# A change to a kernel

A Trainium2 kernel in raw Bass. Each change is traced through the code before it is run; then its result is given, and at the end why.

## The inputs

The reference program's inputs, by name, type and shape:

~~~text
x: float32 [4, 512, 512]
cond_2048: float32 [4, 512]
L0_attn_wq: float32 [512, 512]
L0_attn_wk: float32 [128, 512]
L0_attn_wv: float32 [128, 512]
L0_attn_wo: float32 [512, 512]
L0_cond2_W_ih: float32 [512, 1536]
L0_cond2_W_hh: float32 [512, 1536]
L0_cond2_b_ih: float32 [1536]
L0_cond2_b_hh: float32 [1536]
L0_ffn_gate_w: float32 [16, 512]
L0_ffn_w1: bfloat16 [16, 352, 512]
L0_ffn_w2: bfloat16 [16, 512, 352]
L0_ffn_w3: bfloat16 [16, 352, 512]
L0_ffn_sw1: bfloat16 [704, 512]
L0_ffn_sw2: bfloat16 [512, 704]
L0_ffn_sw3: bfloat16 [704, 512]
~~~

## The kernel

This version passes the check below. Parts that the changes do not touch are left out, as marked.

~~~python
from contextlib import ExitStack
import concourse.bass as bass
from concourse import mybir
P = 128
B, S, D = 4, 512, 512
NKV, G, HD = 8, 4, 16
E, TOPI, SI = 16, 352, 704
KT = D // P
ST = S // P
QT = NKV * G // 4
M3 = 3 * D // P
TB = 64
NBLK = S // TB
TOK = B * TB
SCH = -(-SI // P)
NCH = SCH + E * TOPI // P
NWG = (NCH - SCH) // 2
# ... lines 18 to 20 left out
QS = 2.0 ** -4
CREDIT = 1
COLS, HALFC = 32, 16
GIS = 4
HIDS, W2S = 10, 12
UP, DOWN = 8, 4
# ... lines 27 to 32 left out
def build(nc, a):
    with ExitStack() as ctx:
        def keep(name, shape, dt):
            return ctx.enter_context(nc.sbuf_tensor(name, shape, dt))
        ps = ctx.enter_context(nc.psum_tensor("ps", [P, 8, 512], F32))
        x2T = keep("x2T", [P, KT, B, S], F32)
        whh = keep("whh", [P, 2, KT, 3 * D], F16)
        wih = keep("wih", [P, 2, M3, KT, P], F16)
        bias = keep("bias", [P, 2, M3], F32)
# ... lines 42 to 47 left out
def attention(nc, a, ps, x2T, whh, wih, bias, spare, h):
    with ExitStack() as ctx:
        def sb(name, shape, dt):
            return ctx.enter_context(nc.sbuf_tensor(name, shape, dt))
        def sem(name):
            return ctx.enter_context(nc.semaphore(name))
        stage = sb("stage", [P, M3 * D], F32)
# ... lines 55 to 58 left out
        sums = sb("sums", [P, 8], F32)
        wsc = sb("wsc", [P, 4], F32)
        cs = sb("cs", [P, 2], F32)
        ones = sb("ones", [P, P], F32)
# ... lines 63 to 65 left out
        cst = sb("cst", [P, 8], F32)
# ... lines 67 to 71 left out
        qd = sb("qd", [P, 2, S], F16)
        share = sb("share", [P, ST * 4], F32)
        qq = sb("qq", [P, 2, QT, S], F16)
        va = sb("va", [P, 2, ST, NKV, 2 * HD], F32)
        mx = sb("mx", [P, ST, QT * 4], F32)
        nm = sb("nm", [P, ST, 4, QT * 4], F16)
        nmT = sb("nmT", [P, S], F16)
        ident = sb("ident", [P, P], F16)
        pairW = spare[:, 0:4 * S].bitcast(F16).rearrange("p (w k s) -> p w k s", w=2, k=KT)
        pairX = spare[:, 4 * S:8 * S].bitcast(F16).rearrange("p (w k s) -> p w k s", w=2, k=KT)
        gi0 = spare[:, 0:M3 * B * TB].rearrange("p (m b t) -> p m b t", m=M3, b=B)
        x2s = pairU[:].rearrange("p w k s -> p (w k s)")[:, 0:2 * KT * B * TB].rearrange("p (w k b t) -> p w k b t", w=2, k=KT, b=B)
        turned_out = dist[:, 0].rearrange("p (i r) -> p i r", r=32)
        scaled = dist[:, 1, 0:S // 2].rearrange("p (i r) -> p i r", r=HD)
        halves = dist[:, 2, 0:S // 2].bitcast(F16).rearrange("p (i w r) -> p i w r", w=2, r=HD)
        parts = stage[:, 4 * S:].rearrange("p (n s) -> p n s", n=8)
# ... lines 88 to 101 stand in the diff
        u_done, u_hi, u_lo = sem("u_done"), sem("u_hi"), sem("u_lo")
# ... lines 103 to 109 stand in the diff
        o_done, x2_done, x2s_hi, x2s_lo = sem("o_done"), sem("x2_done"), sem("x2s_hi"), sem("x2s_lo")
# ... lines 111 to 118 stand in the diff
                eng.wait_ge(sem, count)
# ... lines 120 to 125 stand in the diff
        def _(sp):
            def load_grid(b):
                need(sp, hat_abs, b * KT)
                sp.dma_start(grid[:], a["cond"][b:b + 1].to_broadcast([P, D])).then_inc(grid_in, 16)
            def load_x(b):
                sp.dma_start(x2T[:, :, b, :], a["xT"][b].rearrange("(k p) s -> p k s", p=P)).then_inc(x_in[b], 16)
            load_grid(0)
            sp.dma_start(cst[:], a["cst"]).then_inc(cst_in, 16)
            load_x(0)
            sp.dma_start(st_wk, a["wk"].rearrange("p k n -> p (k n)")).then_inc(wk_in, 16)
            sp.dma_start(st_wv, a["wv"].rearrange("p k n -> p (k n)")).then_inc(wv_in, 16)
            sp.dma_start(st_wq, a["wq"].rearrange("p k n -> p (k n)")).then_inc(wq_in, 16)
            for dst, src in ((negR, a["negR"]), (maskR, a["maskR"]), (sel, a["sel"]), (ident, a["ident"]), (bias, a["bias"])):
                sp.dma_start(dst[:], src).then_inc(const_in, 16)
            load_x(1)
# ... lines 141 to 160 stand in the diff
            nc.gpsimd.memset(ones[:], 1.0).then_inc(ones_set, 1)
            nc.gpsimd.memset(va[:], 1.0).then_inc(ones_set, 1)
            def next_grid(b):
                pool.wait_ge(grid_in, 16 * (b + 1))
                nc.gpsimd.tensor_scalar(grid[:], grid[:], 1.0, 0.5, ALU.add, ALU.mult).then_inc(grid_step, 1)
                pool.wait_ge(grid_step, 2 * b + 1)
                nc.gpsimd.tensor_scalar(grid[:], grid[:], float(D - 1), 0.0, ALU.mult, ALU.max).then_inc(grid_step, 1)
                pool.wait_ge(grid_step, 2 * b + 2)
                nc.gpsimd.tensor_scalar(grid[:], grid[:], float(D - 1), None, ALU.min).then_inc(grid_done, 1)
            def hat_low(b):
                pool.wait_ge(hat_hi, b + 1)
                nc.gpsimd.tensor_tensor(pairW[:, 1], dist[:], pairW[:, 0], ALU.subtract).then_inc(hat_lo, 1)
# ... lines 173 to 184 stand in the diff
                    nc.gpsimd.tensor_tensor(pairU[:, 1, n], parts[:, n], pairU[:, 0, n], ALU.subtract).then_inc(u_lo, 1)
            def x2(b):
                for n in range(KT):
                    pool.wait_ge(o_cp, b * KT + n + 1)
                    nc.gpsimd.tensor_tensor(x2T[:, n, b, :], parts[:, 4 + n], x2T[:, n, b, :], ALU.add).then_inc(x2_done, 1)
            def k_low(b):
# ... lines 191 to 221 stand in the diff
                        nc.gpsimd.tensor_tensor(x2s[:, 1, k, 0:B - 1], x2T[:, k, 0:B - 1, 0:TB], x2s[:, 0, k, 0:B - 1],
                                                ALU.subtract).then_inc(x2s_lo, 1)
        @block.scalar
        def _(act):
            def x_high(b):
                act.wait_ge(x_in[b], 16)
                need(act, u_done, b * KT)
                nc.scalar.copy(pairX[:, 0], x2T[:, :, b, :]).then_inc(x_hi, 1)
            def hat_part(b, k):
                act.wait_ge(grid_done, b + 1)
                need(act, hat_lo, b)
                need(act, on_split, (b - 2) * QT)
                nc.scalar.activation(dist[:, k], grid[:], ACT.Abs, bias=cst[:, k:k + 1]).then_inc(hat_abs, 1)
            def hat_end(b):
                act.wait_ge(hat_abs, (b + 1) * KT)
                nc.scalar.activation(dist[:], dist[:], ACT.Relu, bias=1.0, scale=-1.0).then_inc(hat_done, 1)
            def hat_high(b):
                act.wait_ge(hat_done, b + 1)
                need(act, u_done, b * KT)
                nc.scalar.copy(pairW[:, 0], dist[:]).then_inc(hat_hi, 1)
            def sign(dst, src, arrived):
                act.wait_ge(arrived, 16)
                nc.scalar.activation(dst, src, ACT.Sign).then_inc(signed, 1)
            def u_high(b):
                for n in range(KT):
                    act.wait_ge(u_done, b * KT + n + 1)
                    nc.scalar.copy(pairU[:, 0, n], ps[:, 6 + n % 2, :]).then_inc(u_hi, 1)
# ... lines 249 to 256 left out
            def u_parts(b):
                for n in range(KT):
                    act.wait_ge(u_done, b * KT + n + 1)
                    nc.scalar.copy(pairU[:, 0, n], ps[:, 6 + n % 2, :]).then_inc(u_hi, 1)
                    nc.scalar.copy(parts[:, n], ps[:, 6 + n % 2, :]).then_inc(u_cp, 1)
            def o_parts(b):
                for n in range(KT):
                    if b >= 0:
                        act.wait_ge(o_done, b * KT + n + 1)
                        act.wait_ge(cs_ready, 1)
                        nc.scalar.activation(parts[:, 4 + n], ps[:, 6 + n % 2, :], ACT.Identity, scale=cs[:, 1:2]).then_inc(o_cp, 1)
                    next_hat(b + 3, n)
            def kv_parts(b):
                for n in range(2):
                    act.wait_ge(k_done, b * 2 + n + 1)
                    act.wait_ge(u_lo, b * KT + n + 1)
                    nc.scalar.activation(kq[:, b % 2, 0, n], ps[:, 6 + n, :], ACT.Copy, scale=QS).then_inc(k_hi, 1)
                    nc.scalar.activation(parts[:, n], ps[:, 6 + n, :], ACT.Copy, scale=QS).then_inc(k_cp, 1)
                    next_hat(b + 1, KT + n)
                for n in range(2):
# ... lines 277 to 290 stand in the diff
                    nc.scalar.activation(kq[:, b % 2, 0, n], ps[:, 6 + n, :], ACT.Copy, scale=QS).then_inc(k_hi, 1)
                for n in range(2):
                    act.wait_ge(v_done, b * 2 + n + 1)
                    nc.scalar.copy(va[:, b % 2, 2 * n:2 * n + 2, :, 0:HD],
                                   ps[:, 6 + n, 0:2 * P].rearrange("p (t k d) -> p t k d", t=2, k=NKV)).then_inc(v_out, 1)
            def q_twice(b):
# ... lines 297 to 305 stand in the diff
                                         ACT.Identity, bias=bias[:, 0, m:m + 1]).then_inc(gi_done, 1)
            act.wait_ge(ones_set, 1)
            nc.scalar.activation(sums[:, 7:8], ones[:, 0:1], ACT.Abs).then_inc(primed, 1)
            act.wait_ge(cst_in, 16)
            for k in range(KT):
                hat_part(0, k)
            hat_end(0)
            hat_high(0)
# ... lines 314 to 369 stand in the diff
            def link(ins):
                steps[0] += 1
                ins.then_inc(dve_step, 1)
                dve.wait_ge(dve_step, steps[0])
            def u_low(b, n):
                dve.wait_ge(u_done, b * KT + n + 1)
                dve.wait_ge(u_hi, b * KT + n + 1)
                nc.vector.tensor_tensor(pairU[:, 1, n], ps[:, 6 + n % 2, :], pairU[:, 0, n], ALU.subtract).then_inc(u_lo, 1)
            def x2(b, n):
                dve.wait_ge(o_done, b * KT + n + 1)
                nc.vector.scalar_tensor_tensor(out=x2T[:, n, b, :], in0=ps[:, 6 + n % 2, :], scalar=cs[:, 1:2],
                                               in1=x2T[:, n, b, :], op0=ALU.mult, op1=ALU.add).then_inc(x2_done, 1)
            def k_low(b, n):
                dve.wait_ge(k_done, b * 2 + n + 1)
                dve.wait_ge(k_hi, b * 2 + n + 1)
# ... lines 385 to 394 stand in the diff
            def scales():
                dve.wait_ge(total, 1)
                link(nc.vector.tensor_reduce(wsc[:, 3:4], ps[:, 6, 3:7], AX.X, ALU.add))
                link(nc.vector.tensor_scalar(wsc[:, 3:4], wsc[:, 3:4], 1.0 / (2 * D * D), 1e-5, ALU.mult, ALU.max))
                for n, count in enumerate((2 * D * D, 2 * P * D, P * D)):
                    link(nc.vector.tensor_scalar(wsc[:, n:n + 1], ps[:, 6, n:n + 1], 1.0 / count, 1e-5, ALU.mult, ALU.max))
                link(nc.vector.tensor_tensor(cs[:, 0:1], wsc[:, 0:1], wsc[:, 1:2], ALU.mult))
                link(nc.vector.tensor_scalar(cs[:, 0:1], cs[:, 0:1], HD ** -0.5 / (QS * QS), None, ALU.mult))
                link(nc.vector.tensor_tensor(cs[:, 1:2], wsc[:, 2:3], wsc[:, 3:4], ALU.mult))
                dve.sem_inc(cs_ready, 1)
            dve.wait_ge(grid_in, 16)
            link(nc.vector.tensor_scalar(grid[:], grid[:], 1.0, 0.5, ALU.add, ALU.mult))
            link(nc.vector.tensor_scalar(grid[:], grid[:], float(D - 1), 0.0, ALU.mult, ALU.max))
            nc.vector.tensor_scalar(grid[:], grid[:], float(D - 1), None, ALU.min).then_inc(grid_done, 1)
# ... lines 409 to 412 left out
            nc.vector.tensor_tensor(pairX[:, 1], x2T[:, :, 0, :], pairX[:, 0], ALU.subtract).then_inc(x_lo, 1)
            dve.wait_ge(hat_hi, 1)
            nc.vector.tensor_tensor(pairW[:, 1], dist[:], pairW[:, 0], ALU.subtract).then_inc(hat_lo, 1)
            weigh(st_wk, sums[:, 1:2], wk_in)
            weigh(st_wv, sums[:, 2:3], wv_in)
            for n in range(KT):
                u_low(0, n)
                if n == 1:
                    weigh(st_wq, sums[:, 0:1], wq_in)
            for n in range(2):
                k_low(0, n)
# ... lines 424 to 430 stand in the diff
                for i in range(NP):
                    g, half = divmod(i, 2)
                    tile, st = divmod(g, ST)
                    h0 = 4 * tile + 2 * half
# ... lines 435 to 440 stand in the diff
                dve.wait_ge(nm_turned, b + 1)
                nc.vector.tensor_copy(nmT[:], ps[:, 6, 0:S // 2].bitcast(F16)).then_inc(nmT_done, 1)
                if b + 2 < B:
# ... lines 444 to 452 stand in the diff
                    link(nc.vector.tensor_copy(halves[:, :, 0], scaled))
                    link(nc.vector.tensor_tensor(halves[:, :, 1], scaled, halves[:, :, 0], ALU.subtract))
                    nc.vector.transpose(pairO[:, t].rearrange("p (i r) -> p i r", r=32),
                                        halves.rearrange("p i w r -> p i (w r)")).then_inc(on_split, 1)
            for n in range(KT):
                x2(B - 1, n)
            dve.wait_ge(x2s_hi, 2)
            nc.vector.tensor_tensor(x2s[:, 1, :, B - 1], x2T[:, :, B - 1, 0:TB], x2s[:, 0, :, B - 1], ALU.subtract).then_inc(x2s_lo, 1)
        @block.tensor
# ... lines 462 to 474 stand in the diff
                    out = claim(x2_done if b == B - 1 else o_cp, b * KT + n + 1)
                    for t in range(QT):
                        mm = pe.matmul(out, sgo[:, t, n * P:(n + 1) * P], pairO[:, t], start=(t == 0), stop=(t == QT - 1),
                                       skip_group_check=True)
                        if t == QT - 1:
                            mm.then_inc(o_done, 1)
                        yield
            def interpolate(b):
                pe.wait_ge(x_lo, b + 1)
                pe.wait_ge(hat_lo, b + 1)
                for n in range(KT):
                    out = claim(u_cp, (b - 1) * KT + n + 1) if b else claim(u_lo, n + 1)
                    for k in range(KT):
                        for w in range(2):
                            for x in range(2):
                                mm = pe.matmul(out, pairW[:, w, k, n * P:(n + 1) * P], pairX[:, x, k],
                                               start=(k + w + x == 0), stop=(k == KT - 1 and w + x == 2), skip_group_check=True)
# ... lines 492 to 501 stand in the diff
                        for u in range(2):
                            mm = pe.matmul(out, sgk[:, k, n], pairU[:, u, k], start=(k + u == 0), stop=(k == KT - 1 and u == 1),
                                           skip_group_check=True)
                            if k == KT - 1 and u == 1:
                                mm.then_inc(k_done, 1)
                            yield
                for n in range(2):
                    out = claim(v_out, b * 2 + n + 1)
                    for t in range(2):
                        at = (2 * n + t) * P
                        for k in range(KT):
                            for u in range(2):
                                mm = pe.matmul(out[:, t * P:(t + 1) * P], pairU[:, u, k, at:at + P], sgv[:, k],
                                               start=(t + k + u == 0), stop=(k == KT - 1 and u == 1), skip_group_check=True)
# ... lines 516 to 523 stand in the diff
                                           skip_group_check=True)
# ... lines 525 to 537 stand in the diff
                                mm = pe.matmul(out[:, 0:(last - first) * TB], wih[:, w, m, k], x2s[:, x, k, first:last].rearrange("p b t -> p (b t)"),
                                               start=(k + w + x == 0), stop=(k == KT - 1 and w + x == 2), skip_group_check=True)
                                if k == KT - 1 and w + x == 2:
                                    mm.then_inc(g_done, 1)
                                yield
            def beside_scores(b):
                if b + 1 < B:
# ... lines 545 to 557 stand in the diff
                for kk in range(2):
                    for j in range(4):
                        r = slice(32 * j, 32 * j + 32)
                        pe.matmul(ps[:, bank_of(n, j), 0:(st + 1) * P], qq[r, b % 2, tile, at], kq[r, b % 2, kk, tile % 2, 0:(st + 1) * P],
                                  start=(kk == 0), stop=False, skip_group_check=True)
                for c in range(4):
                    for j in range(4):
                        r = slice(32 * j, 32 * j + 32)
                        mm = pe.matmul(ps[:, bank_of(n, j), st * P + 32 * c:(st + 1) * P], negR[r, c], maskR[r, 0, c, 32 * c:P],
                                       start=False, stop=(c == 3), skip_group_check=True)
                        if c == 3 and j % 2:
                            mm.then_inc(s_full, 1)
            def weights_turned(b, g):
                tile, tt = divmod(g, ST)
# ... lines 572 to 575 left out
                for kk in range(2):
                    for j in range(4):
                        r = slice(32 * j, 32 * j + 32)
                        pe.matmul(ps[:, bank_of(n, j), tt * P:S], kq[r, b % 2, kk, tile % 2, at], qq[r, b % 2, tile, tt * P:S],
                                  start=(kk == 0), stop=False, skip_group_check=True)
                for j in range(4):
                    r = slice(32 * j, 32 * j + 32)
                    pe.matmul(ps[:, bank_of(n, j), tt * P:S], sel[r, tile], nmT[r, tt * P:S], start=False, stop=False,
                              skip_group_check=True)
                for c in range(4):
                    for j in range(4):
                        r = slice(32 * j, 32 * j + 32)
                        mm = pe.matmul(ps[:, bank_of(n, j), tt * P:tt * P + 32 * c + 32], negR[r, c], maskR[r, 1, c, 0:32 * c + 32],
                                       start=False, stop=(c == 3), skip_group_check=True)
                        if c == 3 and j % 2:
                            mm.then_inc(s_full, 1)
# ... lines 592 to 628 stand in the diff
                    mm = pe.transpose(ps[:, 6, st * 64:(st + 1) * 64].bitcast(F16), nm[:, st].rearrange("p j h -> p (j h)"), ident[:])
                mm.then_inc(nm_turned, 1)
                pe.wait_ge(nmT_done, b + 1)
                for g in range(NG):
# ... lines 633 to 644 stand in the diff
        def sb(name, shape, dt):
            return ctx.enter_context(nc.sbuf_tensor(name, shape, dt))
        def sem(name):
            return ctx.enter_context(nc.semaphore(name))
        gi1 = sb("gi1", [P, M3, B, TB], F32)
        gi = (spare[:, 0:M3 * B * TB].rearrange("p (m b t) -> p m b t", m=M3, b=B), gi1[:])
# ... lines 651 to 687 left out
        first = sb("first", [P, 2], F32)
# ... lines 689 to 691 left out
        xs_hi, xs_lo, g_done, g_out = sem("xs_hi"), sem("xs_lo"), sem("g_done2"), sem("g_out")
# ... lines 693 to 708 left out
        RB, ZB, NB, WB, YB = 0, 1, 2, 4, 5
        UB = (3, 7)
# ... lines 711 to 713 left out
        def need(eng, sem, count):
            if count > 0:
                eng.wait_ge(sem, count)
# ... lines 717 to 725 left out
        TURN, RESULT, EXPERTS = 7, 9, 10
# ... lines 727 to 732 left out
        LATE = sum(LEFT)
        def gated(i):
            return sum(1 for at in GATE if at <= i)
        UPS = [3, 10, 16, 22, 29, 34, 40, 46, 53, 60]
        DOWNS = [0] * EXPERTS
        for i in range(EXPERTS, TB):
# ... lines 739 to 741 left out
            total = UP * NCH - UPS[EXPERTS - 1] + DOWN * NCH - LATE + NWG - 1
# ... lines 743 to 751 left out
        def _(sp):
            for dst, src in ((gwf[:], a["gate"]), (ne[:], a["ne"]), (identf[:], a["identf"]), (owner[:], a["owner"])):
                sp.dma_start(dst, src).then_inc(init_in, 16)
            def send_gates(j):
                sp.wait_ge(g_out, j + 1)
                sp.dma_start(gi_dram[1 + j // M3, :, j % M3], gis[:, j % GIS].rearrange("p b t -> p (b t)")).then_inc(gi_sent[j % GIS], 16)
# ... lines 758 to 784 left out
        def _(pool):
# ... lines 786 to 849 left out
        def _(act):
# ... lines 851 to 856 left out
            def gates_out(j):
                act.wait_ge(g_done, j + 1)
                m = j % M3
                if j < M3:
                    out = gi1[:, m]
                else:
                    need(act, gi_sent[j % GIS], (j - M3) // GIS * 16)
                    out = gis[:, j % GIS]
                nc.scalar.activation(out, ps[:, YB + j % 2, 0:TOK].rearrange("p (b t) -> p b t", b=B), ACT.Identity,
                                     bias=bias[:, 0, m:m + 1]).then_inc(g_out, 1)
# ... lines 867 to 943 left out
        def _(dve):
# ... lines 945 to 1077 left out
        def _(pe):
            def scan_step(g):
                pe.wait_ge(h_ready, g + 1)
                for gate, (bank, done) in enumerate(((RB, r_done), (ZB, z_done), (NB, n_done))):
                    for k in range(KT):
                        for s in range(2):
                            for j in range(P // COLS):
                                at = gate * D + j * P
                                mm = pe.matmul(ps[j * COLS:(j + 1) * COLS, bank, 0:P], hcur[:, k], whh[:, s, k, at:at + P],
                                               start=(k + s == 0), stop=(k == KT - 1 and s == 1), skip_group_check=True)
                    mm.then_inc(done, 1)
            def later_gates():
                for j in range(GATES):
                    q, m = divmod(j, M3)
                    need(pe, g_out, j - 1)
                    for k in range(KT):
                        pe.wait_ge(xs_lo, q * KT + k + 1)
                        for w in range(2):
                            for x in range(2):
                                mm = pe.matmul(ps[:, YB + j % 2, 0:TOK], wih[:, w, m, k], xs[:, q % 2, x, k].rearrange("p b t -> p (b t)"),
# ... lines 1098 to 1101 left out
            def weigh(f, p):
# ... lines 1103 to 1106 left out
                for c in range(2):
                    mm = pe.matmul(ps[:, WB, c * TOK:(c + 1) * TOK], owner[:, 2 * p + c], dwT[:],
                                   start=(c == 0), stop=True, skip_group_check=True)
                mm.then_inc(weighed, 1)
            def up(f, c):
# ... lines 1112 to 1114 left out
                for w in range(2):
                    for k in range(KT):
                        for s in range(2):
                            mm = pe.matmul(ps[:, UB[u], w * TOK:(w + 1) * TOK], w13[:, u, w, k],
# ... lines 1119 to 1123 left out
            def down(f, c):
# ... lines 1125 to 1129 left out
                for d in range(KT):
                    for s in range(2):
                        mm = pe.matmul(ps[:, YB + d // 2, (d % 2) * TOK:(d % 2 + 1) * TOK], w2[:, n % W2S, d * P:(d + 1) * P],
# ... lines 1133 to 1146 left out
            def logits(f):
# ... lines 1148 to 1154 left out
                for t in range(2):
                    for k in range(KT):
                        for s in range(2):
                            mm = pe.matmul(ps[:, WB, t * 2 * E:(t + 1) * 2 * E],
# ... lines 1159 to 1162 left out
            def turn_weights(f):
                pe.wait_ge(routed, f + 1)
                for t in range(2):
                    mm = pe.transpose(ps[0:E, WB, (t + 1) * P:(t + 2) * P], left[:, t], identf[:])
# ... lines 1167 to 1202 left out
def kernel(x, cond_2048, L0_attn_wq, L0_attn_wk, L0_attn_wv, L0_attn_wo, L0_cond2_W_ih, L0_cond2_W_hh,
# ... lines 1204 to 1232 left out
    cst = np.zeros((P, 8), np.float32)
# ... lines 1234 to 1261 left out
~~~

## The check

Each version is built for the chip and then run in the instruction-level simulator with its race detector on. The run must end, and the outputs must be finite and agree with the reference within bounds. A version can fail by a data race, a semaphore race, a deadlock, NaN or inf, wrong values, a read of memory that it has not written, or a refusal by the build. The simulator fills memory that was never written with NaN and refuses most reads of bytes that still belong to an earlier tile.

## Change 1, to the kernel above

~~~diff
--- before.py
+++ after.py
@@ -88,14 +88,13 @@
         prob = stage[:, 4 * S:].rearrange("p (g j s) -> p g j s", g=2, j=4)
         st_wq, st_wk, st_wv = stage[:, 0:8 * S], stage[:, 8 * S:10 * S], stage[:, 10 * S:11 * S]
         st_wo = x2T[:, :, 2:4, :].rearrange("p k b s -> p k (b s)")
-        st_wih = stage[:, 0:KT * D].rearrange("p (k m) -> p k m", k=KT)
+        st_piece = stage[:, 0:KT * D].rearrange("p (k m) -> p k m", k=KT)
         cst_in, const_in, grid_in, h_in = sem("cst_in"), sem("const_in"), sem("grid_in"), sem("h_in")
         x_in = [sem("x_in%d" % b) for b in range(B)]
-        wk_in, wv_in, wq_in, wo_in, wih_in, whh_in = (
-            sem("wk_in"), sem("wv_in"), sem("wq_in"), sem("wo_in"), sem("wih_in"), sem("whh_in"))
+        wk_in, wv_in, wq_in, wo_in = sem("wk_in"), sem("wv_in"), sem("wq_in"), sem("wo_in")
         signed, summed, total, cs_ready = sem("signed"), sem("summed"), sem("total"), sem("cs_ready")
         ones_set, bias_ready = sem("ones_set"), sem("bias_ready")
-        wih_hi, wih_lo, whh_hi, whh_lo = sem("wih_hi"), sem("wih_lo"), sem("whh_hi"), sem("whh_lo")
+        piece_in, piece_hi, piece_lo = sem("piece_in"), sem("piece_hi"), sem("piece_lo")
         grid_done, grid_step = sem("grid_done"), sem("grid_step")
         hat_abs, hat_done, hat_hi, hat_lo = sem("hat_abs"), sem("hat_done"), sem("hat_hi"), sem("hat_lo")
         x_hi, x_lo = sem("x_hi"), sem("x_lo")
@@ -103,7 +102,7 @@
         k_done, k_hi, k_lo = sem("k_done"), sem("k_hi"), sem("k_lo")
         v_done, v_out = sem("v_done"), sem("v_out")
         q_done, q_dup, q_out = sem("q_done"), sem("q_dup"), sem("q_out")
-        u_cp, k_cp, q_cp, o_cp = sem("u_cp"), sem("k_cp"), sem("q_cp"), sem("o_cp")
+        u_cp, k_cp, o_cp = sem("u_cp"), sem("k_cp"), sem("o_cp")
         s_full, max_done, exp_done, pv_done = sem("s_full"), sem("max_done"), sem("exp_done"), sem("pv_done")
         nm_done, nm_turned, nmT_done = sem("nm_done"), sem("nm_turned"), sem("nmT_done")
         dve_step, pv_read, on_split, primed = sem("dve_step"), sem("pv_read"), sem("on_split"), sem("primed")
@@ -111,8 +110,13 @@
         g_done, gi_done = sem("g_done"), sem("gi_done")
         NG = QT * ST
         NP = 2 * NG
-        QUOTA = ([4, 5, 6, 7] * 8, [4, 6, 7, 9] * 8, [4, 6, 7, 9] * 8,
-                 [0] * 6 + [8] * 4 + [0] * 3 + [10] * 19)
+        QUOTA = ([3, 3, 4, 4] * 8, [3, 4, 5, 6] * 8, [3, 4, 5, 6] * 8,
+                 [0] * 4 + [3, 3, 3, 3] * 7)
+        HEADS_QUOTA = ([4, 4, 0, 0] * 8, [4, 4, 0, 0] * 8, [4, 4, 0, 0] * 8, [6, 6, 4, 0] * 8)
+        EARLY = 4
+        SCALES_AT = 2 + next(g for g in range(QT * ST) if sum(QUOTA[0][:g + 1]) > 4 * KT * KT)
+        PIECES = 2 * 3
+        PER_STAGE = 2
         block = ctx.enter_context(nc.Block())
         def need(eng, sem, count):
             if count > 0:
@@ -120,6 +124,12 @@
         def pair(n):
             at = 2 * (n % 3)
             return ps[:, at:at + 2, :]
+        def halves_of(n):
+            if n < 3:
+                return whh[:, 0, :, n * D:(n + 1) * D], whh[:, 1, :, n * D:(n + 1) * D], st_piece
+            m = slice((n - 3) * KT, (n - 2) * KT)
+            return (wih[:, 0, m].rearrange("p m k c -> p k m c"), wih[:, 1, m].rearrange("p m k c -> p k m c"),
+                    st_piece.rearrange("p k (m c) -> p k m c", m=KT))
         def bank_of(n, j):
             return 2 * ((n + j // 2) % 3) + j % 2
         @block.sync
@@ -141,20 +151,23 @@
             load_grid(1)
             sp.dma_start(st_wo, a["wo"].rearrange("p (k t) n -> p k (t n)", k=KT)).then_inc(wo_in, 16)
             sp.dma_start(h[:], a["h0"]).then_inc(h_in, 16)
+            def load_piece(n):
+                src, gate = ("W_hh", n) if n < 3 else ("W_ih", n - 3)
+                need(sp, piece_lo, n)
+                sp.dma_start(st_piece, a[src][:, :, gate * D:(gate + 1) * D]).then_inc(piece_in, 16)
             sp.wait_ge(signed, 3)
             sp.wait_ge(summed, 3)
-            sp.dma_start(stage[:].rearrange("p (k m) -> p k m", k=KT), a["W_hh"]).then_inc(whh_in, 16)
+            load_piece(0)
             sp.wait_ge(signed, 4)
             sp.wait_ge(summed, 4)
             load_x(2)
+            load_grid(2)
+            load_piece(1)
             load_x(3)
-            load_grid(2)
+            load_piece(2)
             load_grid(3)
-            sp.wait_ge(whh_lo, 1)
-            for gate in range(3):
-                need(sp, wih_hi, gate)
-                need(sp, wih_lo, gate)
-                sp.dma_start(st_wih, a["W_ih"][:, :, gate * D:(gate + 1) * D]).then_inc(wih_in, 16)
+            for n in range(3, PIECES):
+                load_piece(n)
             sp.wait_ge(h_in, 16)
         @block.gpsimd
         def _(pool):
@@ -173,12 +186,13 @@
             def x_low(b):
                 pool.wait_ge(x_hi, b + 1)
                 nc.gpsimd.tensor_tensor(pairX[:, 1], x2T[:, :, b, :], pairX[:, 0], ALU.subtract).then_inc(x_lo, 1)
+            def piece_low(n):
+                high, low, src = halves_of(n)
+                pool.wait_ge(piece_hi, n + 1)
+                nc.gpsimd.tensor_tensor(low, src, high, ALU.subtract).then_inc(piece_lo, 1)
             next_grid(1)
             hat_low(1)
             x_low(1)
-            pool.wait_ge(whh_hi, 1)
-            nc.gpsimd.tensor_tensor(whh[:, 1].rearrange("p k n -> p (k n)"), stage[:],
-                                    whh[:, 0].rearrange("p k n -> p (k n)"), ALU.subtract).then_inc(whh_lo, 1)
             def u_low(b):
                 for n in range(KT):
                     pool.wait_ge(u_cp, (b - 1) * KT + n + 1)
@@ -191,31 +205,23 @@
                 for n in range(2):
                     pool.wait_ge(k_cp, (b - 1) * 2 + n + 1)
                     nc.gpsimd.tensor_tensor(kq[:, b % 2, 1, n], parts[:, n], kq[:, b % 2, 0, n], ALU.subtract).then_inc(k_lo, 1)
-            def q_split(b):
-                for n in range(QT):
-                    pool.wait_ge(q_cp, (b - 1) * QT + n + 1)
-                    nc.gpsimd.tensor_tensor(qq[:, b % 2, n], parts[:, 4 + n % 4], qd[:, n % 2], ALU.add).then_inc(q_out, 1)
             for b in range(B):
-                if b:
-                    m = slice((b - 1) * KT, b * KT)
-                    pool.wait_ge(wih_hi, b)
-                    nc.gpsimd.tensor_tensor(wih[:, 1, m].rearrange("p m k c -> p k m c"),
-                                            st_wih.rearrange("p k (m c) -> p k m c", m=KT),
-                                            wih[:, 0, m].rearrange("p m k c -> p k m c"), ALU.subtract).then_inc(wih_lo, 1)
+                need(pool, on_split, b * QT)
+                if b + 1 < B:
+                    piece_low(PER_STAGE * b)
                 if b + 2 < B:
                     next_grid(b + 2)
                 if b + 1 < B:
                     u_low(b + 1)
+                    piece_low(PER_STAGE * b + 1)
+                if b:
+                    x2(b - 1)
                 if b + 2 < B:
                     x_low(b + 2)
-                if b:
-                    x2(b - 1)
                 if b + 1 < B:
                     k_low(b + 1)
                 if b + 2 < B:
                     hat_low(b + 2)
-                if b + 1 < B:
-                    q_split(b + 1)
                 if b == B - 1:
                     pool.wait_ge(x2s_hi, 1)
                     for k in range(KT):
@@ -277,14 +283,6 @@
                     act.wait_ge(v_done, b * 2 + n + 1)
                     nc.scalar.copy(va[:, b % 2, 2 * n:2 * n + 2, :, 0:HD],
                                    ps[:, 6 + n, 0:2 * P].rearrange("p (t k d) -> p t k d", t=2, k=NKV)).then_inc(v_out, 1)
-            def q_parts(b):
-                for n in range(QT):
-                    act.wait_ge(q_done, b * QT + n + 1)
-                    if n < 4 and b >= 2:
-                        act.wait_ge(x2_done, (b - 2) * KT + n + 1)
-                    act.wait_ge(q_out, b * QT + max(n - 1, n - 3, 0))
-                    nc.scalar.activation(qd[:, n % 2], ps[:, 6 + n % 2, :], ACT.Identity, scale=cst[:, 4:5]).then_inc(q_dup, 1)
-                    nc.scalar.activation(parts[:, 4 + n % 4], ps[:, 6 + n % 2, :], ACT.Copy, scale=QS).then_inc(q_cp, 1)
             def k_and_v(b):
                 for n in range(2):
                     act.wait_ge(k_done, b * 2 + n + 1)
@@ -297,9 +295,13 @@
                 for n in range(QT):
                     act.wait_ge(q_done, b * QT + n + 1)
                     need(act, q_out, b * QT + n - 1)
-                    nc.scalar.activation(qd[:, n % 2], ps[:, 6 + n % 2, :], ACT.Identity, scale=cst[:, 4:5]).then_inc(q_dup, 1)
-            def gi_part(first, last):
-                for m in range(M3):
+                    nc.scalar.activation(qd[:, n % 2], ps[:, n, :], ACT.Identity, scale=cst[:, 4:5]).then_inc(q_dup, 1)
+            def piece_high(n):
+                high, low, src = halves_of(n)
+                act.wait_ge(piece_in, 16 * (n + 1))
+                nc.scalar.copy(high, src).then_inc(piece_hi, 1)
+            def gi_part(first, last, count):
+                for m in range(count):
                     at = m + (0 if first == 0 else M3)
                     act.wait_ge(g_done, at + 1)
                     nc.scalar.activation(gi0[:, m, first:last], ps[:, 6 + m % 2, 0:(last - first) * TB].rearrange("p (b t) -> p b t", t=TB),
@@ -314,56 +316,50 @@
             sign(sgk[:].rearrange("p k n c -> p (k n c)"), st_wk, wk_in)
             sign(sgv[:].rearrange("p k c -> p (k c)"), st_wv, wv_in)
             u_high(0)
-            hat_end(1)
             sign(sgq[:].rearrange("p k n c -> p (k n c)"), st_wq, wq_in)
             act.wait_ge(ones_set, 2)
             k_and_v(0)
+            hat_end(1)
             hat_high(1)
             x_high(1)
             q_twice(0)
             sign(sgo[:].rearrange("p (k t) d -> p k (t d)", k=KT), st_wo, wo_in)
+            act.wait_ge(summed, 3)
             for b in range(B):
-                if b == 0:
-                    act.wait_ge(whh_in, 16)
-                    nc.scalar.copy(whh[:, 0].rearrange("p k n -> p (k n)"), stage[:]).then_inc(whh_hi, 1)
-                else:
-                    m = slice((b - 1) * KT, b * KT)
-                    act.wait_ge(wih_in, 16 * b)
-                    nc.scalar.copy(wih[:, 0, m].rearrange("p m k c -> p k m c"),
-                                   st_wih.rearrange("p k (m c) -> p k m c", m=KT)).then_inc(wih_hi, 1)
-                if b == 0:
-                    act.wait_ge(whh_lo, 1)
+                if b + 1 < B:
+                    piece_high(PER_STAGE * b)
+                act.wait_ge(q_done, (b + 1) * QT)
                 need(act, pv_done, b * NG)
                 if b + 1 < B:
                     u_parts(b + 1)
+                    piece_high(PER_STAGE * b + 1)
                 if b + 2 < B:
                     x_high(b + 2)
                 o_parts(b - 1)
                 if b + 1 < B:
                     kv_parts(b + 1)
-                    q_parts(b + 1)
                 if b == 0:
                     act.wait_ge(cs_ready, 1)
                 if b == B - 1:
                     act.wait_ge(bias_ready, 1)
                     act.wait_ge(x2_done, b * KT)
                     nc.scalar.copy(x2s[:, 0, :, 0:B - 1], x2T[:, :, 0:B - 1, 0:TB]).then_inc(x2s_hi, 1)
-                    gi_part(0, B - 1)
+                    gi_part(0, B - 1, EARLY)
                 for i in range(NP):
                     g, half = divmod(i, 2)
                     tt = g % ST
                     act.wait_ge(s_full, b * 2 * NP + NP + i + 1)
                     if i == 0 and b + 1 < B:
                         act.wait_ge(k_lo, (b + 2) * 2)
-                    if i == 2 and b + 1 < B:
-                        act.wait_ge(q_out, (b + 2) * QT)
+                    if i == 2 and b:
+                        act.wait_ge(x2_done, b * KT)
                     if g >= 2:
                         act.wait_ge(pv_done, b * NG + g - 1)
                     nc.scalar.activation(prob[:, g % 2, 2 * half:2 * half + 2, tt * P:S],
                                          pair(b * 2 * NP + NP + i)[:, :, tt * P:S], ACT.Exp, scale=cs[:, 0:1]).then_inc(exp_done, 1)
             act.wait_ge(x2_done, B * KT)
             nc.scalar.copy(x2s[:, 0, :, B - 1], x2T[:, :, B - 1, 0:TB]).then_inc(x2s_hi, 1)
-            gi_part(B - 1, B)
+            gi_part(B - 1, B, M3)
         @block.vector
         def _(dve):
             steps = [0]
@@ -385,10 +381,17 @@
                 nc.vector.scalar_tensor_tensor(out=kq[:, b % 2, 1, n], in0=ps[:, 6 + n, :], scalar=QS, in1=kq[:, b % 2, 0, n],
                                                op0=ALU.mult, op1=ALU.subtract).then_inc(k_lo, 1)
             def q_split(b, n):
+                bank = 7 if b else n
                 dve.wait_ge(q_done, b * QT + n + 1)
+                if b:
+                    nc.vector.tensor_scalar(qd[:, n % 2], ps[:, bank, :], cst[:, 4:5], None, ALU.mult).then_inc(q_dup, 1)
                 dve.wait_ge(q_dup, b * QT + n + 1)
-                nc.vector.scalar_tensor_tensor(out=qq[:, b % 2, n], in0=ps[:, 6 + n % 2, :], scalar=QS, in1=qd[:, n % 2],
+                nc.vector.scalar_tensor_tensor(out=qq[:, b % 2, n], in0=ps[:, bank, :], scalar=QS, in1=qd[:, n % 2],
                                                op0=ALU.mult, op1=ALU.add).then_inc(q_out, 1)
+            def gates_out(m):
+                dve.wait_ge(g_done, m + 1)
+                nc.vector.tensor_scalar(gi0[:, m, 0:B - 1], ps[:, 7, 0:(B - 1) * TB].rearrange("p (b t) -> p b t", t=TB),
+                                        bias[:, 0, m:m + 1], None, ALU.add).then_inc(gi_done, 1)
             def weigh(src, dst, arrived):
                 dve.wait_ge(arrived, 16)
                 nc.vector.tensor_reduce(dst, src, AX.X, ALU.add, apply_absolute_value=True).then_inc(summed, 1)
@@ -424,7 +427,6 @@
             weigh(st_wo, sums[:, 3:7], wo_in)
             for n in range(QT):
                 q_split(0, n)
-            scales()
             dve.wait_ge(const_in, 5 * 16)
             nc.vector.tensor_tensor(bias[:, 0, 0:2 * KT], bias[:, 0, 0:2 * KT], bias[:, 1, 0:2 * KT], ALU.add).then_inc(bias_ready, 1)
             for b in range(B):
@@ -435,6 +437,8 @@
                     dve.wait_ge(s_full, b * 2 * NP + i + 1)
                     nc.vector.tensor_reduce(mx[:, st, h0:h0 + 2], pair(b * 2 * NP + i)[:, :, 0:(st + 1) * P], AX.X,
                                             ALU.max).then_inc(max_done, 1)
+                    if b == 0 and i == 2 * SCALES_AT + 1:
+                        scales()
                 dve.wait_ge(max_done, (b + 1) * NP)
                 nc.vector.tensor_scalar(nm[:], mx[:].unsqueeze(2).to_broadcast([P, ST, 4, QT * 4]), -1.0, None,
                                         ALU.mult).then_inc(nm_done, 1)
@@ -444,9 +448,13 @@
                     dve.wait_ge(hat_lo, b + 3)
                 need(dve, o_done, b * KT)
                 for t in range(QT):
+                    if b + 1 < B:
+                        q_split(b + 1, t)
+                    else:
+                        gates_out(EARLY + t)
                     dve.wait_ge(pv_done, b * NG + (t + 1) * ST)
                     need(dve, on_split, b * QT + t)
-                    nc.vector.transpose(turned_out, ps[:, 6 + t % 2, :].rearrange("p (i r) -> p i r", r=32)).then_inc(pv_read, 1)
+                    nc.vector.transpose(turned_out, ps[:, 6, :].rearrange("p (i r) -> p i r", r=32)).then_inc(pv_read, 1)
                     dve.wait_ge(pv_read, b * QT + t + 1)
                     link(nc.vector.reciprocal(share[:], turned_out[:, :, HD]))
                     link(nc.vector.tensor_tensor(scaled, turned_out[:, :, 0:HD], share[:].unsqueeze(2).to_broadcast([P, ST * 4, HD]), ALU.mult))
@@ -462,13 +470,14 @@
         def _(pe):
             claimed = [0]
             held = {}
-            def claim(freed, count):
-                j = claimed[0] % 2
-                claimed[0] += 1
-                if j in held:
-                    pe.wait_ge(*held[j])
-                held[j] = (freed, count)
-                return ps[:, 6 + j, :]
+            def claim(freed, count, bank=None):
+                if bank is None:
+                    bank = 6 + claimed[0] % 2
+                    claimed[0] += 1
+                if bank in held:
+                    pe.wait_ge(*held[bank])
+                held[bank] = (freed, count)
+                return ps[:, bank, :]
             def out_product(b):
                 pe.wait_ge(on_split, (b + 1) * QT)
                 for n in range(KT):
@@ -492,10 +501,9 @@
                                 if k == KT - 1 and w + x == 2:
                                     mm.then_inc(u_done, 1)
                                 yield
-            def keys_values_queries(b):
+            def keys_values(b):
                 pe.wait_ge(u_lo, (b + 1) * KT)
-                if b == 0:
-                    pe.wait_ge(signed, 3)
+                pe.wait_ge(signed, 2)
                 for n in range(2):
                     out = claim(k_cp, (b - 1) * 2 + n + 1) if b else claim(k_lo, n + 1)
                     for k in range(KT):
@@ -516,8 +524,10 @@
                                 if t == 1 and k == KT - 1 and u == 1:
                                     mm.then_inc(v_done, 1)
                                 yield
+            def queries(b):
+                pe.wait_ge(signed, 3)
                 for n in range(QT):
-                    out = claim(q_cp, (b - 1) * QT + n + 1) if b else claim(q_out, n + 1)
+                    out = claim(q_out, b * QT + n + 1, 7 if b else n)
                     for k in range(KT):
                         for u in range(2):
                             mm = pe.matmul(out, sgq[:, k, n], pairU[:, u, k], start=(k + u == 0), stop=(k == KT - 1 and u == 1),
@@ -525,13 +535,19 @@
                             if k == KT - 1 and u == 1:
                                 mm.then_inc(q_done, 1)
                             yield
-            def first_gates(first, last):
+            def weight_sums():
+                sums_at = claim(cs_ready, 1)
+                claim(cs_ready, 1)
+                pe.wait_ge(summed, 4)
+                pe.wait_ge(ones_set, 2)
+                pe.matmul(sums_at[:, 0:7], ones[:], sums[:, 0:7], start=True, stop=True).then_inc(total, 1)
+                yield
+            def first_gates(first, last, begin, end, bank=None):
                 pe.wait_ge(x2s_lo, KT if first == 0 else KT + 1)
                 pe.wait_ge(x2s_hi, 1 if first == 0 else 2)
-                pe.wait_ge(wih_hi, 3)
-                pe.wait_ge(wih_lo, 3)
-                for m in range(M3):
-                    out = claim(gi_done, m + 1 + (0 if first == 0 else M3))
+                pe.wait_ge(piece_lo, PIECES)
+                for m in range(begin, end):
+                    out = claim(gi_done, m + 1 + (0 if first == 0 else M3), bank)
                     for k in range(KT):
                         for w in range(2):
                             for x in range(2):
@@ -545,13 +561,22 @@
                     yield from interpolate(b + 1)
                 if b:
                     yield from out_product(b - 1)
+                else:
+                    yield from weight_sums()
                 if b + 1 < B:
-                    yield from keys_values_queries(b + 1)
+                    yield from keys_values(b + 1)
                 else:
-                    yield from first_gates(0, B - 1)
+                    yield from first_gates(0, B - 1, 0, EARLY)
+            def beside_heads(b):
+                if b + 1 < B:
+                    yield from queries(b + 1)
+                else:
+                    yield from first_gates(0, B - 1, EARLY, M3, 7)
             def scores(b, g):
                 tile, st = divmod(g, ST)
                 n = b * 2 * NP + 2 * g
+                if st == 0:
+                    pe.wait_ge(q_out, b * QT + tile + 1)
                 if g:
                     pe.wait_ge(max_done, b * NP + 2 * g - 1)
                 at = slice(st * P, (st + 1) * P)
@@ -592,37 +617,30 @@
             def heads_out(b, g):
                 tile, tt = divmod(g, ST)
                 pe.wait_ge(exp_done, b * NP + 2 * g + 2)
-                if tt == 0 and tile >= 2:
-                    pe.wait_ge(pv_read, b * QT + tile - 1)
+                if tt == 0 and tile:
+                    pe.wait_ge(pv_read, b * QT + tile)
                 for j in range(4):
-                    mm = pe.matmul(ps[32 * j:32 * j + 32, 6 + tile % 2, tt * P:S], va[:, b % 2, tt, 4 * (tile % 2) + j],
+                    mm = pe.matmul(ps[32 * j:32 * j + 32, 6, tt * P:S], va[:, b % 2, tt, 4 * (tile % 2) + j],
                                    prob[:, g % 2, j, tt * P:S], start=(tt == 0), stop=(tt == ST - 1), skip_group_check=True)
                 mm.then_inc(pv_done, 1)
-            def bank_free():
-                for j in range(2):
-                    pe.wait_ge(*held[j])
-            for _ in interpolate(0):
-                pass
-            for _ in keys_values_queries(0):
-                pass
-            sums_at = claim(cs_ready, 1)
-            claim(cs_ready, 1)
-            pe.wait_ge(summed, 4)
-            pe.wait_ge(ones_set, 2)
-            pe.matmul(sums_at[:, 0:7], ones[:], sums[:, 0:7], start=True, stop=True).then_inc(total, 1)
+            for part in (interpolate, keys_values, queries):
+                for _ in part(0):
+                    pass
             pe.wait_ge(const_in, 5 * 16)
             for b in range(B):
-                beside = beside_scores(b)
+                beside, within = beside_scores(b), beside_heads(b)
+                claimed[0] = 0
                 need(pe, exp_done, b * NP)
-                need(pe, q_out, (b + 1) * QT)
+                pe.wait_ge(k_lo, (b + 1) * 2)
                 for g in range(NG):
                     scores(b, g)
                     for _ in range(QUOTA[b][g]):
                         next(beside, None)
                 for _ in beside:
                     pass
-                bank_free()
+                pe.wait_ge(*held[6])
                 pe.wait_ge(nm_done, b + 1)
+                pe.wait_ge(v_out, (b + 1) * 2)
                 if b == 0:
                     pe.wait_ge(cs_ready, 1)
                 for st in range(ST):
@@ -633,12 +651,14 @@
                     weights_turned(b, g)
                     if g:
                         heads_out(b, g - 1)
+                    for _ in range(HEADS_QUOTA[b][g]):
+                        next(within)
                 heads_out(b, NG - 1)
-                for j in range(2):
-                    held[j] = (pv_read, (b + 1) * QT - 1 + j)
+                held[6] = (pv_read, (b + 1) * QT)
+            claimed[0] = 0
             for _ in out_product(B - 1):
                 pass
-            for _ in first_gates(B - 1, B):
+            for _ in first_gates(B - 1, B, 0, M3):
                 pass
 def scan_and_ffn(nc, a, ps, x2T, whh, wih, bias, spare, h, gi_dram):
     with ExitStack() as ctx:
~~~

### Trace

1. Hunks in order.
   - Names: `st_piece`, `piece_in/hi/lo` replace the whh/wih semaphores; `q_cp` goes.
   - Constants: new `QUOTA`, `HEADS_QUOTA`, `EARLY`, `SCALES_AT`, `PIECES`.
   - `halves_of(n)` picks whh or wih views.
   - SP: six piece loads, one at a time.
   - Pool: `piece_low`, a wait on `on_split`, reordered x2/x_low, `q_split` gone.
   - ACT: `q_parts` gone, `q_twice` reads `ps[:, n]`, `piece_high`, a `q_done` wait, `hat_end(1)` later, `gi_part` with a count.
   - DVE: `q_split` from bank 7 or n, `gates_out`, `scales()` inside the score loop, pv from bank 6 only.
   - PE: `claim` with a bank, `queries`, `weight_sums`, `beside_heads`, changed waits in `scores` and `heads_out`.

2. Sizes. KT=4, ST=4, QT = 8*4//4 = 8, NG=32, NP=64, M3=12. `stage` has 6144 columns. `st_piece` is columns 0 to 2047 and `parts`/`prob` are 2048 to 6143, so they do not overlap. W_hh gate n is `n*D:(n+1)*D`, which fits `[P, KT, D]`.

3. Do the pieces reach an end? `load_piece(0)` waits `signed` 3 and `summed` 3, so st_wk, st_wv and st_wq have been read. ACT `piece_high(n)` waits `piece_in` 16(n+1), Pool waits `piece_hi` n+1, and SP waits `piece_lo` n before refilling. ACT's read precedes Pool's through `piece_hi`, so `piece_lo` covers both. Stages 0, 1, 2 take pieces 0/1, 2/3, 4/5. `load_grid(3)` needs `hat_abs` 12, from hat 2 in stage 0, and is queued after piece 2, which needs `piece_lo` 2, also stage 0. No cycle is visible there. The body of `next_hat` is left out.

4. Are `parts` overwritten too early? ACT waits `summed` 3 before the loop, so DVE has read st_wq. In the exp loop i=0 waits `k_lo` (b+2)*2 and i=2 waits `x2_done` b*KT. `prob[:, 1]` is parts 4 to 7, read by Pool's `x2(b-1)`, whose last increment brings b*KT. This is closed by the new `if i == 2 and b:` wait.

5. Quotas. `interpolate` yields 4*4*4 = 64. The sums of QUOTA[0] are 56 after g=15, then 59, 62, 66 at g=18, so `weight_sums` is issued at g=18 and SCALES_AT is 20. DVE enters `scales()` after the reduction of g=20, and PE does not need that reduction in order to issue g=18. The total arrives. Four u claims go to 6,7,6,7, so the sums land in bank 6, which `scales` reads. HEADS_QUOTA gives 64 nexts for 8 tiles of 8 yields, and for b=3 16*8 = 128 nexts for gates 4 to 11 at 16 yields each. `next(within)` is never called past the last yield.

6. Heads phase, bank 7. Query n is issued at g=4n and 4n+1 and claims with `q_out` of the one before. DVE runs `q_split(b+1, t)` before waiting for `pv_done` of tile t. For t=1, DVE needs q_done 2 (g=5), PE needs q_out 1 (before pv of tile 0) and `pv_read` 1 at the heads_out of g=4, which is issued at g=5. DVE supplies pv_read 1 once heads_out(3) is done, issued at g=4. There is no cycle. Bank 6 alone holds the heads, and `if tt == 0 and tile:` waits for `pv_read` of the tile before. The pairU reads by `queries(b+1)` end before `u_parts(b+2)`, since ACT waits `q_done` (b+2)*QT at the next stage.

7. The prologue. `queries(0)` calls `claim(q_out, b * QT + n + 1, 7 if b else n)`, so queries 0 to 7 go to banks 0 to 7. Banks 0 to 5 are not yet held, and 6 and 7 wait `v_out` 1 and 2. Afterwards held[0] = (q_out, 1), held[1] = (q_out, 2), held[2] = (q_out, 3), held[3] = (q_out, 4), up to held[7] = (q_out, 8). The readers of bank n are ACT `nc.scalar.activation(qd[:, n % 2], ps[:, n, :] ...)` and DVE `in0=ps[:, bank, :]`, the latter incrementing `q_out`.

8. Who next writes banks 0 to 5? The scores do, and they do not use `claim`. Question: what orders `scores(0, 0)` after those reads? The PE waits between are `const_in` 80, `need(pe, exp_done, 0)` (nothing) and `pe.wait_ge(k_lo, 2)`. The removed line is `need(pe, q_out, (b + 1) * QT)`, which asked for q_out 8. In `scores`, g=0 gives tile=0, st=0, so the wait is `q_out` >= 1; `if g:` skips `max_done`. Then n=0 and `bank_of(0, j)` is 0, 1, 2, 3 for j = 0..3. Matmuls therefore write banks 0, 1, 2, 3, with start=True.

9. q_out 1 says only that `q_split(0, 0)` has finished with bank 0. Bank 1 is still to be read by ACT (n=1) and DVE (n=1), and banks 2 and 3 likewise. ACT's n=2 even needs `q_out` 1 before it starts, so its read of bank 2 becomes free at the same increment as PE's write to bank 2. Does `k_lo` 2 help? It comes from `k_low(0, n)`, which is before the q_splits on the DVE queue, so it orders nothing later. `signed` and `v_out` are earlier too. The Trainium skill's page on PSUM asks for semaphore guards by bank and quadrant, since two engines on one bank at once is a collision. Nothing here supplies that for banks 1 to 3.

10. Does the schedule make it real? DVE runs `weigh(st_wo, ...)`, a reduction over 4096 columns behind a late DMA, before `q_split(0, 0)`. PE needs no DVE result after `k_low(0, 1)` to issue all eight queries, so PE can well be parked at q_out 1 when DVE starts splitting. It then overwrites banks 1 to 3 under ACT and DVE. For g=1, `max_done` 1 follows all q_splits on the DVE queue, so banks 4 and 5 are covered; only g=0 is open.

11. Remaining places. At b>=1 queries use bank 7 alone, so the per-tile `q_out` wait suffices there and `exp_done` covers banks 0 to 5. `gates_out` reads bank 7 with a [P,1] bias and writes fp32 SBUF, one PSUM input, legal. The late `v_out` wait precedes the first `heads_out`.

12. Forecast: the first fault met is at `scores(0, 0)`, where PE writes PSUM banks 1 to 3 while the ACT and DVE reads of queries 1 to 3 are unordered with it. A race detector should report it before wrong values could be compared. No build fault or deadlock was found.

Verdict before the run: it fails with a data race (chance of passing: 6 in 100).

### Result

The version failed with a data race.

~~~text
PsumBankConflict: PSUM bank conflict (core 0): PE WRITE(ps) and the earlier Activation READ(ps) both use PSUM bank 1, partitions 0-31, and nothing orders them: the earlier instruction is Activation instruction #27 and engine PE is only synchronized with Activation instructions through #26.
Prior Instruction I-267 : ACT Activation wait:S[q_done]>=2 out=[dt.float16@qd_set+512:[[1024, 128], [1, 512]]] in=[dt.float32@ps_set+512:[[4096, 128], [1, 512]], 0, dt.float32@cst_set+4:[[8, 128], [1, 1]], 0] func=ActivationFunctionType.Identity  update:S[q_dup]++1
Current Instruction I-2606 :  PE Matmult out=[dt.float32@ps_set+512:[[4096, 128], [1, 128]]] in=[dt.float16@kq_set+131072:[[4096, 32], [1, 128]], dt.float16@qq_set+262144:[[8192, 32], [1, 128]]] start_tensor_calc=True stop_tensor_calc=False tile_size=(32, 128) tile_position=(32, 0) 
~~~

## Trying a fix

Step 9 found this fault. PE instruction I-2606 writes bank 1 in `scores(0, 0)`; the prior Activation I-267 is `q_twice`'s n=1 read, gated by `q_done` 2. A full `q_out` wait at b=0 orders all prologue readers, ACT's included through `q_dup`.

~~~diff
--- before.py
+++ after.py
@@ -115,5 +115,5 @@
         HEADS_QUOTA = ([4, 4, 0, 0] * 8, [4, 4, 0, 0] * 8, [4, 4, 0, 0] * 8, [6, 6, 4, 0] * 8)
         EARLY = 4
-        SCALES_AT = 2 + next(g for g in range(QT * ST) if sum(QUOTA[0][:g + 1]) > 4 * KT * KT)
+        SCALES_AT = next(g for g in range(QT * ST) if sum(QUOTA[0][:g + 1]) > 4 * KT * KT)
         PIECES = 2 * 3
         PER_STAGE = 2
@@ -633,4 +633,6 @@
                 need(pe, exp_done, b * NP)
                 pe.wait_ge(k_lo, (b + 1) * 2)
+                if b == 0:
+                    pe.wait_ge(q_out, QT)
                 for g in range(NG):
                     scores(b, g)
~~~

Eight `q_out` increments precede DVE's score loop, so the new wait can end. A deadlock lay behind the race: at g=18 the 65th `next` issues `weight_sums` and the 66th waits for `cs_ready`, while `scales()` stood behind the reductions of g=20. Without the added 2 it follows g=18, whose scores are already issued. Left-out hat code remains the main risk. Chance of passing: 80 in 100.

The patched version passed the check.

The pass bears out both edits together; neither was tested alone, so the deadlock given for `SCALES_AT` rests on counting, and the patched version was not run on a chip. The race is cured with more order than needed: `scores(0, 0)` writes banks 0 to 3, for which `q_out` 4 suffices. Waiting for `QT` gives up its overlap with splits 4 to 7; the per-tile waits stay for later batches. No further place in the printed lines shows the slip; lines left out, such as those in `weights_turned`, could not be checked.

## Why change 1 failed

A wait before a PSUM write has to cover the last access by another engine to every bank and quadrant written, not only the operand that the write consumes. The message and the Trainium skill's PSUM page carry the rule: two engines on one bank and quadrant must be ordered. Before the change, queries stayed in banks 6 and 7 behind `claim`, and scores waited for every split. On a chip the race could do harm, depending on timing: `PSUM_COLLISION` with wrong reads, or query data overwritten.

The trace in hindsight. The forecast was right; steps 7 to 9 decided it.

Step 5's "The total arrives" is true, but the step stops before asking whether `cs_ready` is reached. Through g=17, 62 yields are spent, and g=18 takes four more: the 65th `next` issues `weight_sums`, and the 66th enters `keys_values(1)`, whose `claim` on bank 6 waits for `cs_ready`. With `SCALES_AT` 20, DVE sets it only after g=20's reduction, whose scores PE cannot reach: a deadlock by the code, not run. Step 12's "No build fault or deadlock was found" inherits this miss.

Step 3 noted that the body of `next_hat` is left out. Step 10's timing is likely, not shown.

To carry over. When a change moves results into PSUM banks that another phase writes outside the claim bookkeeping, list every bank and quadrant the first such write touches and compare the wait count with the last access by another engine to each. When work is interleaved by quotas, also find the exact yield at which the next claim blocks and check that its release needs nothing issued later.
